# A change to a kernel

A Trainium2 kernel in raw Bass. Each change is traced through the code before it is run; then its result is given, and at the end why.

## The inputs

From the reference program:

~~~python
kernel_name = 'mk_flamingo_gated_d2_seqx_r4_393e32'
~~~

The reference program's inputs, by name, type and shape:

~~~text
x: float32 [2, 512, 256]
ctx_1024: float32 [2, 1024, 256]
mask_BxS2_ff1: float32 [2, 1024]
mask_BxS2_ik0: int32 [2, 1024]
g_xattn: float32 [2]
g_ffn: float32 [2]
L0_xattn_cos: float32 [1024, 32]
L0_xattn_sin: float32 [1024, 32]
L0_xattn_ln_lat_g: float32 [256]
L0_xattn_ln_lat_b: float32 [256]
L0_xattn_ln_ctx_g: float32 [256]
L0_xattn_ln_ctx_b: float32 [256]
L0_xattn_Wq: float32 [256, 1024]
L0_xattn_Wkv: float32 [256, 2048]
L0_xattn_Wo: float32 [1024, 256]
L0_xattn_bo: float32 [256]
L0_ffn_clip_x: float32 [1]
L0_ffn_clip_down: float32 [1]
L0_ffn_w_gate: float32 [704, 256]
L0_ffn_w_up: float32 [704, 256]
L0_ffn_w_down: float32 [256, 704]
L1_xattn_Wq: float32 [256, 256]
L1_xattn_bq: float32 [256]
L1_xattn_Wk: float32 [256, 256]
L1_xattn_bk: float32 [256]
L1_xattn_Wv: float32 [256, 256]
L1_xattn_bv: float32 [256]
L1_xattn_Wo: float32 [256, 256]
L1_xattn_bo: float32 [256]
L1_ffn_kernel: float32 [256, 256]
L1_ffn_bias: float32 [256]
L1_ffn_a: float32 [256, 16]
L1_ffn_b: float32 [16, 256]
~~~

## The kernel

This version passes the check below. Parts that the changes do not touch are left out, as marked.

~~~python
from contextlib import ExitStack
import concourse.bass as bass
from concourse import mybir
F32 = mybir.dt.float32
F32R = mybir.dt.float32r
BF16 = mybir.dt.bfloat16
I32 = mybir.dt.int32
ALU = mybir.AluOpType
ACT = mybir.ActivationFunctionType
AX = mybir.AxisListType
ABSMAX = bass.bass_isa.ReduceOp.absmax
P = 128
D = 256
KC = D // P
NB = 2
S = 512
SK = 1024
QT = S // P
KT = SK // P
NT = NB * QT
CT = NB * KT
TOK = NB * S
CTOK = NB * SK
H0 = 16
DH0 = 64
INNER = H0 * DH0
PAIRS = H0 // 2
# ... lines 28 to 30 left out
FF = 704
FT = -(-FF // P)
# ... lines 33 to 40 left out
def f32(ap):
    return ap.bitcast(F32)
class Steps:
    def __init__(self, engine, semaphore):
        self.engine, self.semaphore, self.count = engine, semaphore, 0
# ... lines 46 to 58 left out
def allocate(nc, ctx, tag):
    def sb(name, shape, dt=F32):
        return ctx.enter_context(nc.sbuf_tensor(f"{tag}_{name}", shape, dt))
    def ps(name, shape, dt=F32):
        return ctx.enter_context(nc.psum_tensor(f"{tag}_{name}", shape, dt))
    def sem(name):
        return ctx.enter_context(nc.semaphore(f"{tag}_{name}"))
# ... lines 66 to 68 left out
        last = steps.step(dve.bn_stats(stats[:, t, :], x[:, t, :]))
    steps.done(last)
    for t in range(tiles):
        last = steps.step(dve.bn_aggr(mv[:, t, :], stats[:, t, :]))
# ... lines 73 to 77 left out
        last = steps.step(dve.tensor_scalar(y[:, t, :], x[:, t, :], mv[:, t, 0:1], rstd[:, t:t + 1],
                                            ALU.subtract, ALU.mult))
    steps.done(last)
def prepare(nc, A, K):
    with ExitStack() as ctx:
        sb, ps, sem = allocate(nc, ctx, "prep")
# ... lines 84 to 89 left out
        w_rows = sb("w_rows", [P, 2, KC, D])
# ... lines 91 to 98 left out
        values = sb("values", [P, 3, S])
# ... lines 100 to 106 left out
        tr = [ps(f"tr{i}", [P, S]) for i in range(4)]
# ... lines 108 to 111 left out
        s_rows = sem("rows")
        s_tr, s_evac, s_split = sem("tr"), sem("evac"), sem("split")
# ... lines 114 to 117 left out
        chunks = ([("cos", h) for h in range(2)] + [("sin", h) for h in range(2)]
                  + [("w", m) for m in range(2)]
                  + [("raw", (k, c)) for k in range(KC) for c in range(CT // 4)]
                  + [("ctx", (k, c)) for k in range(KC) for c in range(CT // 4)]
                  + [("lat", (k, c)) for k in range(KC) for c in range(NT // 4)])
# ... lines 123 to 131 left out
        block = ctx.enter_context(nc.Block())
# ... lines 133 to 157 left out
        def _(act):
# ... lines 159 to 178 left out
            for c, (kind, index) in enumerate(chunks):
# ... lines 180 to 190 left out
                else:
# ... lines 192 to 194 left out
                    act.activation(destination(kind, index)[0], tr[c % 4][:, :], ACT.Identity,
                                   bias=ln_b[:, i, k:k + 1], scale=ln_g[:, i, k:k + 1]).then_inc(s_evac, 1)
# ... lines 197 to 204 left out
        @block.gpsimd
        def _(pool):
            pool.memset(K["ident"][:, :], 0.0).then_inc(s_ident0, 1)
            pool.memset(K["ones"][:, :], 1.0)
            pool.wait_ge(s_ident0, 1)
            pool.affine_select(out=K["ident"][:, :], in_=K["ident"][:, :], compare_op=ALU.not_equal, fill=1.0,
                               base=0, pattern=[[-1, P]], channel_multiplier=1).then_inc(s_ident, 1)
        @block.vector
        def _(dve):
            steps = Steps(dve, s_dve)
            dve.wait_ge(s_load["rot"], 32)
            for q in range(4):
                steps.step(dve.tensor_copy(rot_quad[:, 0, :, q, :], rot_rows[:, 0]))
                last = steps.step(dve.tensor_scalar(rot_quad[:, 1, :, q, :], rot_rows[:, 1],
                                                    1.0 if q % 2 == 0 else -1.0, None, ALU.mult))
            steps.done(last)
            dve.sem_inc(s_rows, 1)
            dve.wait_ge(s_load["ctx"], 32)
            layer_norm_statistics(dve, None, steps, ctx_rows, CT, stats, mv, rstd, s_var, s_std)
            dve.wait_ge(s_std, 1)
            layer_norm_rows(dve, steps, ctx_rows, ctx_norm, CT, mv, rstd)
            dve.sem_inc(s_rows, 1)
            dve.wait_ge(s_load["x"], 32)
            for n, (src, dst) in enumerate(((K["x"], x_norm), (x_norm, x_norm))):
                layer_norm_statistics(dve, None, steps, src, NT, stats, mv, rstd, s_var, s_std)
                dve.wait_ge(s_std, n + 2)
                layer_norm_rows(dve, steps, src, dst, NT, mv, rstd)
            dve.sem_inc(s_rows, 1)
            dve.wait_ge(s_load["mask"], 32)
            steps.step(dve.tensor_scalar(bias[:, :], verse[:, :], 0.0, VERSE_BIAS, ALU.is_gt, ALU.mult))
# ... lines 235 to 238 left out
            dve.tensor_tensor(bias_lo, bias[:, :], f32(bias_hi), ALU.subtract).then_inc(s_bias, 1)
            for c, (kind, index) in enumerate(chunks):
                if kind not in split_kinds:
                    continue
                slot, hi, lo = destination(kind, index)
                dve.wait_ge(s_evac, c + 1)
                steps.link(dve.tensor_copy(hi, slot))
                dve.tensor_tensor(lo, slot, f32(hi), ALU.subtract).then_inc(s_split, 1)
# ... lines 247 to 255 left out
            for j in range(CT // 2):
                dve.wait_ge(s_vmm, j + 1)
                for i in range(2):
                    last = dve.tensor_tensor(K["v1"][:, 2 * j + i, :], tr[2 + j % 2][:, i * D:(i + 1) * D],
# ... lines 260 to 262 left out
        def _(pe):
            pe.wait_ge(s_ident, 1)
            for c, (kind, index) in enumerate(chunks):
# ... lines 266 to 273 left out
                for i in range(4):
                    if kind in ("cos", "sin"):
                        src = rot_quad[:, 0 if kind == "cos" else 1, 4 * index + i].rearrange("p q d -> p (q d)")
                    elif kind == "w":
                        src = w_rows[:, index, i % 2, (i // 2) * P:(i // 2 + 1) * P]
                    else:
                        k, g = index
                        rows = {"raw": ctx_rows, "ctx": ctx_norm, "lat": x_norm}[kind]
                        src = rows[:, 4 * g + i, k * P:(k + 1) * P]
# ... lines 283 to 302 left out
def attend_rotary(nc, A, K):
    with ExitStack() as ctx:
        sb, ps, sem = allocate(nc, ctx, "rot")
        w_rows = sb("w_rows", [P, KC, 3, P])
        w_hi = sb("w_hi", [P, KC, 2, P], F32R)
        w_lo = sb("w_lo", [P, KC, 2, P], F32R)
        w_v = sb("w_v", [P, KC, P])
        keys = [[sb(f"keys{b}{h}", [P, SK], F32R) for h in range(2)] for b in range(2)]
        q_hi = [[sb(f"q_hi{b}{h}", [P, S], F32R) for h in range(2)] for b in range(2)]
        q_lo = [[sb(f"q_lo{b}{h}", [P, S], F32R) for h in range(2)] for b in range(2)]
        values = [sb(f"values{b}", [P, KT, P]) for b in range(2)]
# ... lines 314 to 319 stand in the diff
        k_hi = sb("k_hi", [P, SK], F32R)
        k_lo = sb("k_lo", [P, SK], F32R)
# ... lines 322 to 352 stand in the diff
                cols = bass.ts(pair, P)
# ... lines 354 to 360 stand in the diff
                    for src, dst in ((qs_hi, q_hi), (qs_lo, q_lo)):
# ... lines 362 to 389 stand in the diff
        def _(pe):
# ... lines 391 to 413 stand in the diff
                        at = b * SK + ((chunk - 3) * 4 + t) * P
                        for k in range(KC):
                            mm = pe.matmul(out[:, t * P:(t + 1) * P], K["ctxT"][:, k, at:at + P], w_v[:, k, :],
                                           start=k == 0, stop=k == KC - 1)
                mm.then_inc(s_proj, 1)
            def score(n, b, kt):
                u = KT * n + kt
                pe.wait_ge(s_exp, u + 1)
                for h in range(2):
                    k_tile = keys[b][h][:, kt * P:(kt + 1) * P]
                    out = scores[kt % 2][:, h * S:(h + 1) * S]
                    pe.matmul(out, k_tile, q_hi[b][h][:, :], start=True, stop=False)
                    mm = pe.matmul(out, k_tile, q_lo[b][h][:, :], start=False, stop=True)
# ... lines 427 to 578 stand in the diff
                    u = KT * n + kt
# ... lines 580 to 670 stand in the diff
            for t in range(NT):
                dve.wait_ge(s_mm, t + 1)
                if t >= 2:
                    dve.wait_ge(s_out, t - 1)
                dve.tensor_tensor(part[:, t % 2, :], mm_ps[t % 2][:, :], bo[:, :], ALU.add).then_inc(s_part, 1)
                dve.wait_ge(s_part, t + 1)
                dve.scalar_tensor_tensor(out=K["x"][:, t, :], in0=part[:, t % 2, :], scalar=K["gates"][:, 0:1],
                                         in1=K["x"][:, t, :], op0=ALU.mult, op1=ALU.add).then_inc(s_out, 1)
def feed_quantised(nc, A, K):
    with ExitStack() as ctx:
        sb, ps, sem = allocate(nc, ctx, "ffq")
        w_rows = [sb("gate_rows", [P, FT, D]), sb("up_rows", [P, FT, D]), sb("down_rows", [P, KC, FF])]
# ... lines 683 to 705 left out
        part = sb("part", [P, 2, D])
        tr = [ps(f"tr{i}", [P, 2 * S], BF16) for i in range(2)]
        gu = [[ps(f"gu{i}{j}", [P, S]) for j in range(2)] for i in range(2)]
        mm_ps = [ps(f"mm{i}", [P, D]) for i in range(2)]
        s_w = [sem(f"w{i}") for i in range(3)]
        s_dve, s_var, s_std = sem("dve"), sem("var"), sem("std")
        s_wint, s_xint, s_hint = sem("wint"), sem("xint"), sem("hint")
        s_tr, s_evac, s_diag, s_bcast = sem("tr"), sem("evac"), sem("diag"), sem("bcast")
# ... lines 714 to 716 left out
        s_mm, s_part, s_out, s_zero = sem("mm"), sem("part"), sem("out"), sem("zero")
# ... lines 718 to 721 left out
        chunks = w_chunks + x_chunks
        def rows_of(t):
            return P if t < FT - 1 else FLAST
        block = ctx.enter_context(nc.Block())
        @block.sync
        def _(sp):
            for i, w in enumerate((A["w_gate"], A["w_up"])):
                sp.dma_start(w_rows[i][:, 0:FT - 1, :], w[0:(FT - 1) * P, :].rearrange("(t p) d -> p t d", p=P)) \
                    .then_inc(s_w[i], 16)
                sp.dma_start(w_rows[i][0:FLAST, FT - 1, :], w[(FT - 1) * P:FF, :]).then_inc(s_w[i], 16)
            sp.dma_start(w_rows[2][:, :, :], A["w_down"].rearrange("(o p) i -> p o i", p=P)).then_inc(s_w[2], 16)
        @block.gpsimd
        def _(pool):
            for i, part in enumerate((w_rows[0][FLAST:P, FT - 1, :], w_rows[1][FLAST:P, FT - 1, :],
                                      hidden[FLAST:P, FT - 1, :], h_max[:, :, :], w_int[2][:, :, FF:FT * P])):
                pool.memset(part, 0.0).then_inc(s_zero, 1)
                pool.wait_ge(s_zero, i + 1)
            for n, dst in enumerate((XMAX, HMAX)):
                pool.wait_ge(s_amax, n + 1)
                pool.partition_all_reduce(small[:, dst:dst + 1], small[:, 8 + n:9 + n], P, ABSMAX).then_inc(s_all, 1)
# ... lines 742 to 778 left out
            steps.link(dve.tensor_copy(ident_bf[:, :], K["ident"][:, :]))
# ... lines 780 to 795 left out
                dve.tensor_scalar(diag[:, o, :], K["ident"][:, :], w_scale[:, 2, o:o + 1], None, ALU.mult) \
# ... lines 797 to 904 left out
        sb, ps, sem = allocate(nc, ctx, "q2")
        x_norm = sb("x_norm", [P, NT, D])
        x_t = sb("x_t", [P, KC, TOK])
        w_rows = sb("w_rows", [P, KC, D])
# ... lines 909 to 916 left out
        tr = [ps(f"tr{i}", [P, S]) for i in range(4)]
        mm_ps = [ps(f"mm{i}", [P, S]) for i in range(2)]
        s_w, s_dve, s_var, s_std, s_rows = sem("w"), sem("dve"), sem("var"), sem("std"), sem("rows")
        s_tr, s_evac, s_mm, s_q, s_split, s_out = sem("tr"), sem("evac"), sem("mm"), sem("q"), sem("split"), sem("out")
        chunks = [("w", 0)] + [("x", (k, b)) for b in range(NB) for k in range(KC)]
        block = ctx.enter_context(nc.Block())
        @block.sync
        def _(sp):
            sp.dma_start(w_rows[:, :, :], A["wq1"].rearrange("(o p) i -> p o i", p=P)).then_inc(s_w, 16)
            sp.dma_start(bq[:, :], A["bq1"].rearrange("(k p) -> p k", p=P), allow_slow_non_contiguous=True).then_inc(s_w, 16)
            for j in range(KC * NB):
                b, o = j // KC, j % KC
                sp.wait_ge(s_split, j + 1)
                for part, dram in ((q_hi, K["queries_hi"]), (q_lo, K["queries_lo"])):
                    sp.dma_start(dram[o * P:(o + 1) * P, b * S:(b + 1) * S], f32(part[:, j, :])).then_inc(s_out, 16)
            sp.wait_ge(s_out, 32 * KC * NB)
# ... lines 933 to 959 left out
        def _(act):
            act.wait_ge(s_var, 1)
            act.activation(rstd[:, :], rstd[:, :], ACT.Sqrt).then_inc(s_std, 1)
            for c, (kind, index) in enumerate(chunks):
                act.wait_ge(s_tr, c + 1)
                if kind == "w":
                    dst = w_t[:, :, :].rearrange("p k o -> p (k o)")
                else:
                    k, b = index
                    dst = x_t[:, k, b * S:(b + 1) * S]
                act.activation(dst, tr[c % 4][:, :], ACT.Copy).then_inc(s_evac, 1)
# ... lines 971 to 988 left out
def attend_masked(nc, A, K):
    SMALL = 96
    HALVES = 2 * QT * 4
    AHEAD = 4
    with ExitStack() as ctx:
        sb, ps, sem = allocate(nc, ctx, "msk")
        keys = [sb(f"keys{b}", [P, 4, SK], F32R) for b in range(2)]
        queries = [sb(f"queries{b}", [P, 4, S], F32R) for b in range(2)]
        max_queries = [sb(f"max_queries{b}", [SMALL, 4, S], F32R) for b in range(2)]
        values = [sb(f"values{b}", [P, KT, 4, 2, DH1]) for b in range(2)]
        probs = [sb(f"probs{i}", [P, 2 * S]) for i in range(4)]
# ... lines 1000 to 1003 left out
        out_t = sb("out_t", [P, S])
        rden = sb("rden", [P, QT, 4])
        scores = [ps(f"scores{i}", [P, 2 * S]) for i in range(2)]
        half_ps = [ps(f"half{i}", [P, S]) for i in range(2)]
        acc = ps("acc", [P, S])
        aux = ps("aux", [P, S])
# ... lines 1010 to 1014 left out
            sem("half"), sem("red"), sem("max"), sem("neg_hi"), sem("neg"), sem("turn_max"), sem("neg_t"),
            sem("negdma"))
        s_scores, s_exp, s_av, s_values = sem("scores"), sem("exp"), sem("av"), sem("values")
        s_out_t, s_turned, s_rden, s_norm = sem("out_t"), sem("turned"), sem("rden"), sem("norm")
        parts = (("keys_hi", "queries_hi"), ("keys_hi", "queries_lo"), ("keys_lo", "queries_hi"),
                 ("keys_lo", "queries_lo"))
        block = ctx.enter_context(nc.Block())
# ... lines 1022 to 1087 left out
            def attend(n, b, kt):
                pe.wait_ge(s_exp, 16 * n + 2 * kt + 2 + 2)
                for h in range(4):
                    mm = pe.matmul(acc[32 * h:32 * h + 32, :],
                                   values[b][:, kt, h, :, :].rearrange("p a d -> p (a d)"),
                                   probs[(2 * kt + h // 2) % 4][:, (h % 2) * S:(h % 2 + 1) * S],
                                   start=kt == 0, stop=kt == KT - 1)
                mm.then_inc(s_av, 1)
# ... lines 1096 to 1182 left out
            def section(quad, b, more):
                n = 2 * quad + b
                if more:
                    stage_values(quad + b, 1 - b, 8 * n + 2)
# ... lines 1187 to 1211 left out
            def normalise(n, quad, b):
                dve.wait_ge(s_turned, n + 2)
                dve.wait_ge(s_norm, n + 1)
                turned = aux[:, :].rearrange("p (t h c) -> p t h c", t=QT, h=4)
                dve.reciprocal(rden[:, :, :], turned[:, :, :, DH1]).then_inc(s_rden, 1)
                dve.wait_ge(s_rden, n + 1)
                for qt in range(QT):
                    last = dve.tensor_tensor(
                        K["attn_rows"][:, b * QT + qt, :].rearrange("p (g h d) -> p g h d", h=4, d=DH1)[:, quad],
                        turned[:, qt, :, 0:DH1], rden[:, qt, :].unsqueeze(2).to_broadcast([P, 4, DH1]), ALU.mult)
                last.then_inc(s_norm, 1)
            def section(quad, b, more):
                n = 2 * quad + b
                if more:
                    for j in range(HALVES):
                        reduce_half(n + 1, j)
                    negate_max(n + 1)
                normalise(n, quad, b)
            each_section(dve, section)
def finish(nc, A, K):
    with ExitStack() as ctx:
        sb, ps, sem = allocate(nc, ctx, "fin")
        w_rows = sb("w_rows", [P, KC, D])
        w_t = sb("w_t", [P, KC, D])
        rows_t = sb("rows_t", [P, KC, TOK])
        bo = sb("bo", [P, D])
# ... lines 1238 to 1242 left out
        part = sb("part", [P, 2, D])
# ... lines 1244 to 1250 left out
        tr = [ps(f"tr{i}", [P, S]) for i in range(4)]
        mm_ps = [ps(f"mm{i}", [P, D]) for i in range(2)]
        low = [ps(f"low{i}", [RANK, S]) for i in range(2)]
        s_w, s_kern, s_load, s_dve, s_var, s_std, s_rows = (
            sem("w"), sem("kern"), sem("load"), sem("dve"), sem("var"), sem("std"), sem("rows"))
        s_tr, s_evac, s_mm, s_part, s_out = sem("tr"), sem("evac"), sem("mm"), sem("part"), sem("out")
        s_low, s_low_t, s_amax, s_all, s_wint, s_store = (
            sem("low"), sem("low_t"), sem("amax"), sem("all"), sem("wint"), sem("store"))
        chunks = [("w", (0, 0))] + [("attn", (k, b)) for b in range(NB) for k in range(KC)] \
            + [("x", (k, b)) for b in range(NB) for k in range(KC)]
        block = ctx.enter_context(nc.Block())
        @block.sync
        def _(sp):
            sp.dma_start(w_rows[:, :, :], A["wo1"].rearrange("(o p) i -> p o i", p=P)).then_inc(s_w, 16)
            sp.dma_start(kern[:, :, :], A["kern"].rearrange("(k p) n -> p k n", p=P)).then_inc(s_kern, 16)
            sp.dma_start(bo[:, :], A["bo1"].partition_broadcast(P)).then_inc(s_load, 16)
            sp.dma_start(ff_bias[:, :], A["ff_bias"].partition_broadcast(P)).then_inc(s_load, 16)
            sp.dma_start(lora_a[:, :, :], A["lora_a"].rearrange("(k p) n -> p k n", p=P)).then_inc(s_load, 16)
            sp.dma_start(lora_b[:, :], A["lora_b"]).then_inc(s_load, 16)
            for t in range(NT):
                sp.wait_ge(s_out, NT + t + 1)
                sp.dma_start(A["out"][t // QT, (t % QT) * P:(t % QT + 1) * P, :], y[:, t, :]).then_inc(s_store, 16)
            sp.wait_ge(s_store, 16 * NT)
        @block.gpsimd
        def _(pool):
            pool.wait_ge(s_amax, 1)
            pool.partition_all_reduce(small[:, 1:2], small[:, 0:1], P, ABSMAX).then_inc(s_all, 1)
        @block.tensor
        def _(pe):
            def turn(c):
                kind, (k, b) = chunks[c]
                if c >= 4:
                    pe.wait_ge(s_evac, c - 3)
                for i in range(4):
                    if kind == "w":
                        src = w_rows[:, i % 2, (i // 2) * P:(i // 2 + 1) * P]
                    else:
                        src = (K["attn_rows"] if kind == "attn" else x_norm)[:, b * QT + i, k * P:(k + 1) * P]
                    mm = pe.transpose(tr[c % 4][:, i * P:(i + 1) * P], src, K["ident"][:, :])
                mm.then_inc(s_tr, 1)
# ... lines 1291 to 1321 left out
        def _(act):
            def evacuate(c):
                kind, (k, b) = chunks[c]
                act.wait_ge(s_tr, c + 1)
                if kind == "w":
                    dst = w_t[:, :, :].rearrange("p k o -> p (k o)")
                else:
                    dst = (rows_t if kind == "attn" else x_t)[:, k, b * S:(b + 1) * S]
# ... lines 1330 to 1340 left out
        def _(dve):
# ... lines 1342 to 1352 left out
            dve.sem_inc(s_wint, 1)
            dve.wait_ge(s_load, 64)
            def residual(t, bias, gate, dst):
                j = t if gate == 1 else NT + t
                dve.wait_ge(s_mm, j + 1)
                if j >= 2:
                    dve.wait_ge(s_out, j - 1)
                dve.tensor_tensor(part[:, t % 2, :], mm_ps[t % 2][:, :], bias[:, :], ALU.add).then_inc(s_part, 1)
                dve.wait_ge(s_part, j + 1)
                dve.scalar_tensor_tensor(out=dst[:, t, :], in0=part[:, t % 2, :], scalar=K["gates"][:, gate:gate + 1],
                                         in1=K["x"][:, t, :], op0=ALU.mult, op1=ALU.add).then_inc(s_out, 1)
            for t in range(NT):
                residual(t, bo, 1, K["x"])
            dve.wait_ge(s_out, NT)
# ... lines 1367 to 1369 left out
            dve.sem_inc(s_rows, 1)
            for t in range(NT):
                residual(t, ff_bias, 3, y)
def gated_cross_attention(nc, A):
    with ExitStack() as ctx:
        K = {}
        for name, shape, dt in (("x", [P, NT, D], F32), ("gates", [P, 4], F32), ("clips", [P, 2], F32),
# ... lines 1377 to 1383 stand in the diff
                                    ("latT_hi", [P, KC, TOK], F32R), ("latT_lo", [P, KC, TOK], F32R),
                                    ("cosT", [P, SK], F32), ("sinT", [P, SK], F32)):
                K[name] = first.enter_context(nc.sbuf_tensor(f"first_{name}", shape, dt))
            prepare(nc, A, K)
# ... lines 1388 to 1391 left out
        with nc.sbuf_tensor("kept_attn_rows", [P, NT, D], F32) as attn_rows:
# ... lines 1393 to 1419 left out
~~~

## The check

Each version is built for the chip and then run in the instruction-level simulator with its race detector on. The run must end, and the outputs must be finite and agree with the reference within bounds. A version can fail by a data race, a semaphore race, a deadlock, NaN or inf, wrong values, a read of memory that it has not written, or a refusal by the build. The simulator fills memory that was never written with NaN and refuses most reads of bytes that still belong to an earlier tile.

## Change 1, to the kernel above

~~~diff
--- before.py
+++ after.py
@@ -314,6 +314,7 @@
         probs = [sb(f"probs{i}", [P, 2 * S]) for i in range(4)]
         sum_first = sb("sum_first", [P, 2 * S])
         sum_last = sb("sum_last", [P, 2 * S])
+        swapped = sb("swapped", [P, 2, S])
         rot_a = sb("rot_a", [P, S])
         rot_b = sb("rot_b", [P, S])
         rot_k = sb("rot_k", [P, 2, S])
@@ -322,31 +323,36 @@
         qs_hi = sb("qs_hi", [P, S], F32R)
         qs_lo = sb("qs_lo", [P, S], F32R)
         out_t = sb("out_t", [P, S])
-        rden = sb("rden", [P, QT * 2])
-        out_rows = [sb(f"out_rows{b}", [P, QT, P]) for b in range(2)]
+        rden = sb("rden", [P, S])
+        out_n = [sb(f"out_n{b}", [P, S]) for b in range(2)]
         scores = [ps(f"scores{i}", [P, 2 * S]) for i in range(2)]
         proj = [ps(f"proj{i}", [P, S]) for i in range(2)]
         acc = ps("acc", [P, S])
-        aux = ps("aux", [P, S])
-        s_w, s_wsplit = sem("w"), sem("wsplit")
+        den = ps("den", [P, S])
+        s_w, s_wsplit_hi, s_wsplit = sem("w"), sem("wsplit_hi"), sem("wsplit")
         s_proj = sem("proj")
-        s_qhi, s_rotk, s_khi = sem("qhi"), sem("rotk"), sem("khi")
-        s_proj_dve, s_proj_act = sem("proj_dve"), sem("proj_act")
-        s_rot = sem("rot")
-        s_qs, s_ks = sem("qs"), sem("ks")
-        s_qdma, s_kdma = sem("qdma"), sem("kdma")
+        s_swap, s_turn_a, s_turn, s_rotk, s_khi = sem("swap"), sem("turn_a"), sem("turn"), sem("rotk"), sem("khi")
+        s_qhi, s_qs, s_ks = sem("qhi"), sem("qs"), sem("ks")
+        s_values = sem("values")
+        s_qdma, s_kdma = sem("qdma"), [sem(f"kdma{c}") for c in range(2)]
         s_scores, s_exp, s_clip = sem("scores"), sem("exp"), sem("clip")
         s_sum_first, s_sum_last, s_av = sem("sum_first"), sem("sum_last"), sem("av")
-        s_out_t, s_den, s_rden, s_turned, s_norm = sem("out_t"), sem("den"), sem("rden"), sem("turned"), sem("norm")
+        s_out_t, s_den, s_rden, s_norm = sem("out_t"), sem("den"), sem("rden"), sem("norm")
         s_store = [sem(f"store{b}") for b in range(NB)]
-        s_wsplit_hi = sem("wsplit_hi")
+        SUMS = 5
         block = ctx.enter_context(nc.Block())
         def each_section(engine, section):
-            with engine.Fori(0, PAIRS - 1) as pair:
+            for b in range(NB):
+                section(0, b, True)
+            with engine.Fori(1, PAIRS - 1) as pair:
                 for b in range(NB):
                     section(pair, b, True)
             for b in range(NB):
                 section(PAIRS - 1, b, b == 0)
+        def is_first(pair, b):
+            return isinstance(pair, int) and pair == 0 and b == 0
+        def is_last_pair(pair):
+            return isinstance(pair, int) and pair == PAIRS - 1
         @block.sync
         def _(sp):
             def load_weights(pair):
@@ -354,7 +360,7 @@
                 for m, w in enumerate((A["wq"], A["wkv"][:, 0:INNER], A["wkv"][:, INNER:2 * INNER])):
                     sp.dma_start(w_rows[:, :, m, :], w.rearrange("(k p) n -> p k n", p=P)[:, :, cols]) \
                         .then_inc(s_w, 16)
-            def spread(n, parity):
+            def spread_queries(n, parity):
                 sp.wait_ge(s_qs, n + 1)
                 for h in range(2):
                     rows = slice(h * DH0, (h + 1) * DH0)
@@ -362,28 +368,38 @@
                         for half in range(2):
                             sp.dma_start(f32(dst[parity][h][half * DH0:(half + 1) * DH0, :]), f32(src[rows, :])) \
                                 .then_inc(s_qdma, 16)
-                sp.wait_ge(s_ks, 2 * n + 2)
+            def spread_keys(n, parity, c):
+                pos = slice(c * S, (c + 1) * S)
+                sp.wait_ge(s_ks, 2 * n + c + 1)
                 for h in range(2):
                     rows = slice(h * DH0, (h + 1) * DH0)
                     for half, src in enumerate((k_hi, k_lo)):
-                        sp.dma_start(f32(keys[parity][h][half * DH0:(half + 1) * DH0, :]), f32(src[rows, :])) \
-                            .then_inc(s_kdma, 16)
+                        sp.dma_start(f32(keys[parity][h][half * DH0:(half + 1) * DH0, pos]), f32(src[rows, pos])) \
+                            .then_inc(s_kdma[c], 16)
+            def store_output(n, pair, b):
+                sp.wait_ge(s_norm, n + 1)
+                sp.dma_start(K["attended_t"][bass.ts(pair, P), b * S:(b + 1) * S], out_n[b][:, :]) \
+                    .then_inc(s_store[b], 16)
             for b in range(NB):
                 sp.sem_inc(s_store[b], 16)
             load_weights(0)
-            spread(0, 0)
+            spread_queries(0, 0)
+            for c in range(2):
+                spread_keys(0, 0, c)
             def section(pair, b, more):
                 n = 2 * pair + b
-                if more and b == 0:
+                if b == 0 and not is_last_pair(pair):
                     sp.wait_ge(s_wsplit, pair + 1)
-                    if not isinstance(pair, int):
-                        load_weights(pair + 1)
+                    load_weights(pair + 1)
                 if more:
-                    spread(n + 1, 1 - b)
-                sp.wait_ge(s_norm, n + 2)
-                sp.dma_start(K["attended"].rearrange("(t p) c -> p t c", p=P)[:, b * QT:(b + 1) * QT, bass.ts(pair, P)],
-                             out_rows[b][:, :, :]).then_inc(s_store[b], 16)
+                    spread_queries(n + 1, 1 - b)
+                if not is_first(pair, b):
+                    store_output(n - 1, pair - 1 + b, 1 - b)
+                if more:
+                    for c in range(2):
+                        spread_keys(n + 1, 1 - b, c)
             each_section(sp, section)
+            store_output(2 * PAIRS - 1, PAIRS - 1, 1)
             for b in range(NB):
                 sp.wait_ge(s_store[b], 16 * PAIRS + 16)
         @block.tensor
@@ -391,23 +407,18 @@
             def project(n, b, chunk):
                 out = proj[(b + chunk) % 2]
                 if chunk < 2:
-                    pe.wait_ge(s_proj_act, 2 * n + 1 + chunk)
+                    pe.wait_ge(s_values, 2 * n + 1 + chunk)
                 elif chunk == 2:
                     pe.wait_ge(s_qs, n + 1)
                 else:
-                    pe.wait_ge(s_proj_dve, 2 * n + chunk - 2)
-                if chunk == 0:
-                    passes = [(w, x, k) for w, x in ((w_hi, K["latT_hi"]), (w_hi, K["latT_lo"]), (w_lo, K["latT_hi"]))
-                              for k in range(KC)]
+                    pe.wait_ge(s_swap, 2 * n + chunk - 2)
+                    pe.wait_ge(s_turn_a, 2 * n + chunk - 2)
+                if chunk < 3:
+                    at = b * S if chunk == 0 else b * SK + (chunk - 1) * S
+                    x_hi, x_lo = (K["latT_hi"], K["latT_lo"]) if chunk == 0 else (K["ctxT_hi"], K["ctxT_lo"])
+                    passes = [(w, x, k) for w, x in ((w_hi, x_hi), (w_hi, x_lo), (w_lo, x_hi)) for k in range(KC)]
                     for i, (w, x, k) in enumerate(passes):
-                        mm = pe.matmul(out[:, :], w[:, k, 0, :], x[:, k, b * S:(b + 1) * S],
-                                       start=i == 0, stop=i == len(passes) - 1)
-                elif chunk < 3:
-                    at = b * SK + (chunk - 1) * S
-                    passes = [(w, x, k) for w, x in ((w_hi, K["ctxT_hi"]), (w_hi, K["ctxT_lo"]), (w_lo, K["ctxT_hi"]))
-                              for k in range(KC)]
-                    for i, (w, x, k) in enumerate(passes):
-                        mm = pe.matmul(out[:, :], w[:, k, 1, :], x[:, k, at:at + S],
+                        mm = pe.matmul(out[:, :], w[:, k, min(chunk, 1), :], x[:, k, at:at + S],
                                        start=i == 0, stop=i == len(passes) - 1)
                 else:
                     for t in range(4):
@@ -427,152 +438,169 @@
                 mm.then_inc(s_scores, 1)
             def attend(n, b, kt):
                 pe.wait_ge(s_clip, KT * n + kt + 1)
+                if kt == 0:
+                    pe.wait_ge(s_values, 2 * n + 4)
+                    pe.wait_ge(s_out_t, n + 1)
                 for h in range(2):
                     rows = slice(h * DH0, (h + 1) * DH0)
                     mm = pe.matmul(acc[rows, :], values[b][:, kt, rows], probs[kt % 4][:, h * S:(h + 1) * S],
                                    start=kt == 0, stop=kt == KT - 1)
                 mm.then_inc(s_av, 1)
-            pe.sem_inc(s_turned, 1)
+            def denominators(n):
+                pe.wait_ge(s_norm, n + 1)
+                for i, part in enumerate((sum_first, sum_last)):
+                    pe.wait_ge((s_sum_first, s_sum_last)[i], (SUMS * (n + 2), n + 2)[i])
+                    for h in range(2):
+                        mm = pe.matmul(den[h * DH0:(h + 1) * DH0, :], K["ones"][:, 0:DH0], part[:, h * S:(h + 1) * S],
+                                       start=i == 0, stop=i == 1)
+                mm.then_inc(s_den, 1)
             pe.sem_inc(s_den, 1)
             pe.wait_ge(s_wsplit, 1)
             for chunk in range(5):
                 project(0, 0, chunk)
             def section(pair, b, more):
                 n = 2 * pair + b
-                at_step = {0: (0,), 1: (1,), 3: (2,), 4: (3,)}
                 pe.wait_ge(s_qdma, 16 * 8 * (n + 1))
-                pe.wait_ge(s_kdma, 16 * 4 * (n + 1))
-                pe.wait_ge(s_proj_act, 2 * n + 4)
-                pe.wait_ge(s_out_t, n + 1)
                 for kt in range(KT):
+                    if kt % 4 == 0:
+                        pe.wait_ge(s_kdma[kt // 4], 16 * 4 * (n + 1))
                     score(n, b, kt)
-                    if more:
-                        if kt == 0 and b == 1:
+                    if more and 2 <= kt < 7:
+                        if kt == 2 and b == 1:
                             pe.wait_ge(s_wsplit, pair + 2)
-                        for chunk in at_step.get(kt, ()):
-                            project(n + 1, 1 - b, chunk)
+                        project(n + 1, 1 - b, kt - 2)
                     if kt >= 2:
                         attend(n, b, kt - 2)
-                attend(n, b, KT - 2)
-                attend(n, b, KT - 1)
-                if more:
-                    project(n + 1, 1 - b, 4)
-                pe.wait_ge(s_sum_first, 3 * n + 3)
-                pe.wait_ge(s_sum_last, 3 * n + 6)
-                pe.wait_ge(s_norm, n + 1)
-                for qt in range(QT):
-                    for h in range(2):
-                        at = h * S + qt * P
-                        for i, part in enumerate((sum_first, sum_last)):
-                            mm = pe.matmul(aux[:, qt * 2 + h:qt * 2 + h + 1], part[:, at:at + P], K["ones"][:, 0:1],
-                                           start=i == 0, stop=i == 1)
-                mm.then_inc(s_den, 1)
-                pe.wait_ge(s_rden, n + 1)
-                pe.wait_ge(s_out_t, n + 2)
-                for qt in range(QT):
-                    mm = pe.transpose(aux[:, qt * P:(qt + 1) * P], out_t[:, qt * P:(qt + 1) * P], K["ident"][:, :])
-                mm.then_inc(s_turned, 1)
+                    elif not is_first(pair, b):
+                        attend(n - 1, 1 - b, KT - 2 + kt)
+                        if kt == 1:
+                            denominators(n - 1)
             each_section(pe, section)
+            for kt in (KT - 2, KT - 1):
+                attend(2 * PAIRS - 1, 1, kt)
+            denominators(2 * PAIRS - 1)
         @block.scalar
         def _(act):
             act.sem_inc(s_exp, 2)
-            act.sem_inc(s_proj_act, 2)
+            act.sem_inc(s_values, 2)
             act.sem_inc(s_out_t, 1)
             def queries_hi(n, b, first=False):
                 act.wait_ge(s_proj, 5 * n + 1)
                 if not first:
                     act.wait_ge(s_qdma, 16 * 8 * n)
                 act.activation(qs_hi[:, :], proj[b][:, :], ACT.Copy).then_inc(s_qhi, 1)
+            def swap_keys(n, b, c, first=False):
+                act.wait_ge(s_proj, 5 * n + 2 + c)
+                if not first:
+                    act.wait_ge(s_turn, 2 * n + c - 1)
+                for q in range(4):
+                    src, dst = slice(32 * (q ^ 1), 32 * (q ^ 1) + 32), slice(32 * q, 32 * q + 32)
+                    last = act.activation(swapped[dst, c, :], proj[(b + 1 + c) % 2][src, :], ACT.Copy)
+                last.then_inc(s_swap, 1)
             def values_out(n, b, c):
                 act.wait_ge(s_proj, 5 * n + 4 + c)
                 act.activation(values[b][:, 4 * c:4 * c + 4, :].rearrange("p t d -> p (t d)"),
-                               proj[(b + 3 + c) % 2][:, :], ACT.Copy).then_inc(s_proj_act, 1)
+                               proj[(b + 3 + c) % 2][:, :], ACT.Copy).then_inc(s_values, 1)
+            def output_out(n):
+                act.wait_ge(s_av, KT * n + KT + 4)
+                act.wait_ge(s_norm, n + 1)
+                act.activation(out_t[:, :], acc[:, :], ACT.Copy).then_inc(s_out_t, 1)
             queries_hi(0, 0, first=True)
-            values_out(0, 0, 0)
-            values_out(0, 0, 1)
+            for c in range(2):
+                swap_keys(0, 0, c, first=True)
+            for c in range(2):
+                values_out(0, 0, c)
             def section(pair, b, more):
                 n = 2 * pair + b
                 for kt in range(KT):
                     u = KT * n + kt
                     act.wait_ge(s_scores, u + 1)
                     act.wait_ge(s_av, u + 1)
-                    if kt >= 4:
-                        act.wait_ge(s_sum_first, 3 * n + (1, 1, 2, 3)[kt - 4])
+                    if kt in (2, 3):
+                        act.wait_ge(s_sum_last, n + 1)
                     else:
-                        act.wait_ge(s_sum_last, 3 * n + (1, 1, 2, 3)[kt])
+                        act.wait_ge(s_sum_first, SUMS * n + {0: 4, 1: 5, 4: 6, 5: 6, 6: 7, 7: 8}[kt])
                     act.activation(probs[kt % 4][:, :], scores[kt % 2][:, :], ACT.Exp, scale=DH0 ** -0.5) \
                         .then_inc(s_exp, 1)
-                    if more and kt == 0:
-                        queries_hi(n + 1, 1 - b)
-                    if more and kt == 5:
-                        values_out(n + 1, 1 - b, 0)
-                act.wait_ge(s_av, KT * n + KT + 4)
-                act.wait_ge(s_turned, n + 1)
-                act.activation(out_t[:, :], acc[:, :], ACT.Copy).then_inc(s_out_t, 1)
-                if more:
-                    values_out(n + 1, 1 - b, 1)
+                    if kt == 1 and not is_first(pair, b):
+                        output_out(n - 1)
+                    if more:
+                        if kt == 2:
+                            queries_hi(n + 1, 1 - b)
+                        elif kt in (3, 4):
+                            swap_keys(n + 1, 1 - b, kt - 3)
+                        elif kt in (5, 6):
+                            values_out(n + 1, 1 - b, kt - 5)
             each_section(act, section)
+            output_out(2 * PAIRS - 1)
         @block.gpsimd
         def _(pool):
             pool.sem_inc(s_av, 4)
+            pool.sem_inc(s_sum_first, SUMS)
             def section(pair, b, more):
                 n = 2 * pair + b
-                for kt in range(1, 4):
+                for kt in range(1, SUMS + 1):
                     pool.wait_ge(s_clip, KT * n + kt + 1)
                     if kt == 1:
                         pool.wait_ge(s_den, n + 1)
                         pool.tensor_tensor(sum_first[:, :], probs[0][:, :], probs[1][:, :], ALU.add) \
                             .then_inc(s_sum_first, 1)
                     else:
-                        pool.wait_ge(s_sum_first, 3 * n + kt - 1)
-                        pool.tensor_tensor(sum_first[:, :], sum_first[:, :], probs[kt][:, :], ALU.add) \
+                        pool.wait_ge(s_sum_first, SUMS * (n + 1) + kt - 1)
+                        pool.tensor_tensor(sum_first[:, :], sum_first[:, :], probs[kt % 4][:, :], ALU.add) \
                             .then_inc(s_sum_first, 1)
             each_section(pool, section)
         @block.vector
         def _(dve):
-            dve.sem_inc(s_sum_last, 3)
+            dve.sem_inc(s_sum_last, 1)
             dve.sem_inc(s_norm, 1)
-            def split_weights(pair):
-                dve.wait_ge(s_w, 48 * (pair + 1))
-                dve.tensor_copy(w_v[:, :, :], w_rows[:, :, 2, :])
-                dve.tensor_copy(w_hi[:, :, :, :], w_rows[:, :, 0:2, :]).then_inc(s_wsplit_hi, 1)
-                dve.wait_ge(s_wsplit_hi, pair + 1)
-                dve.tensor_tensor(w_lo[:, :, :, :], w_rows[:, :, 0:2, :], f32(w_hi[:, :, :, :]), ALU.subtract) \
-                    .then_inc(s_wsplit, 1)
+            def split_weights(pair, step):
+                if step == 0:
+                    dve.wait_ge(s_w, 48 * (pair + 1))
+                    dve.tensor_copy(w_v[:, :, :], w_rows[:, :, 2, :])
+                    dve.tensor_copy(w_hi[:, :, :, :], w_rows[:, :, 0:2, :]).then_inc(s_wsplit_hi, 1)
+                else:
+                    dve.wait_ge(s_wsplit_hi, pair + 1)
+                    dve.tensor_tensor(w_lo[:, :, :, :], w_rows[:, :, 0:2, :], f32(w_hi[:, :, :, :]), ALU.subtract) \
+                        .then_inc(s_wsplit, 1)
             def queries_lo(n, b):
                 dve.wait_ge(s_qhi, n + 1)
                 dve.tensor_tensor(qs_lo[:, :], proj[b][:, :], f32(qs_hi[:, :]), ALU.subtract).then_inc(s_qs, 1)
-            def turn_keys(n, b, c, part, first=False):
+            def turn_keys(n, b, c, first=False):
                 pos = slice(c * S, (c + 1) * S)
-                chunk = proj[(b + 1 + c) % 2]
-                if part == 0:
-                    dve.wait_ge(s_proj, 5 * n + 2 + c)
-                    if not first or c > 0:
-                        dve.wait_ge(s_rotk, 2 * n + c)
-                    if not first:
-                        dve.wait_ge(s_ks, 2 * n + c - 1)
-                    dve.tensor_tensor(rot_a[:, :], chunk[:, :], K["cosT"][:, pos], ALU.mult)
-                for q in (0, 1) if part == 0 else (2, 3):
-                    src, dst = slice(32 * (q ^ 1), 32 * (q ^ 1) + 32), slice(32 * q, 32 * q + 32)
-                    last = dve.tensor_tensor(rot_b[dst, :], chunk[src, :], K["sinT"][src, pos], ALU.mult)
-                if part == 1:
-                    last.then_inc(s_proj_dve, 1)
-                    dve.wait_ge(s_proj_dve, 2 * n + c + 1)
-                    dve.tensor_tensor(rot_k[:, c, :], rot_a[:, :], rot_b[:, :], ALU.add).then_inc(s_rotk, 1)
-            def split_keys(n, c, first=False):
-                pos = slice(c * S, (c + 1) * S)
+                dve.wait_ge(s_proj, 5 * n + 2 + c)
+                if not first or c > 0:
+                    dve.wait_ge(s_rotk, 2 * n + c)
+                dve.tensor_tensor(rot_a[:, :], proj[(b + 1 + c) % 2][:, :], K["cosT"][:, pos], ALU.mult) \
+                    .then_inc(s_turn_a, 1)
+                dve.wait_ge(s_swap, 2 * n + c + 1)
+                dve.tensor_tensor(rot_b[:, :], swapped[:, c, :], K["sinT"][:, pos], ALU.mult).then_inc(s_turn, 1)
+                dve.wait_ge(s_turn, 2 * n + c + 1)
+                if not first:
+                    dve.wait_ge(s_ks, 2 * n + c - 1)
+                dve.tensor_tensor(rot_k[:, c, :], rot_a[:, :], rot_b[:, :], ALU.add).then_inc(s_rotk, 1)
                 dve.wait_ge(s_rotk, 2 * n + c + 1)
-                if c == 0 and not first:
-                    dve.wait_ge(s_kdma, 16 * 4 * n)
+                if not first:
+                    dve.wait_ge(s_kdma[c], 16 * 4 * n)
                 dve.tensor_copy(k_hi[:, pos], rot_k[:, c, :]).then_inc(s_khi, 1)
                 dve.wait_ge(s_khi, 2 * n + c + 1)
                 dve.tensor_tensor(k_lo[:, pos], rot_k[:, c, :], f32(k_hi[:, pos]), ALU.subtract).then_inc(s_ks, 1)
-            split_weights(0)
+            def invert(n, part):
+                dve.wait_ge(s_den, n + 2)
+                half = slice(part * S // 2, (part + 1) * S // 2)
+                if part == 0:
+                    dve.wait_ge(s_norm, n + 1)
+                dve.reciprocal(rden[:, half], den[:, half]).then_inc(s_rden, 1)
+            def normalise(n, pair, b):
+                dve.wait_ge(s_out_t, n + 2)
+                dve.wait_ge(s_rden, 2 * n + 2)
+                dve.wait_ge(s_store[b], 16 * pair + 16)
+                dve.tensor_tensor(out_n[b][:, :], out_t[:, :], rden[:, :], ALU.mult).then_inc(s_norm, 1)
+            for step in range(2):
+                split_weights(0, step)
             queries_lo(0, 0)
             for c in range(2):
-                turn_keys(0, 0, c, 0, first=True)
-                turn_keys(0, 0, c, 1, first=True)
-                split_keys(0, c, first=True)
+                turn_keys(0, 0, c, first=True)
             def section(pair, b, more):
                 n = 2 * pair + b
                 for kt in range(KT):
@@ -580,91 +608,56 @@
                     slot = probs[kt % 4]
                     dve.wait_ge(s_exp, u + 3)
                     dve.tensor_scalar(slot[:, :], slot[:, :], EXP_HI, EXP_LO, ALU.min, ALU.max).then_inc(s_clip, 1)
-                    if kt >= 5:
-                        dve.wait_ge(s_clip, u + 1)
-                        if kt == 5:
-                            dve.wait_ge(s_den, n + 1)
-                            dve.tensor_tensor(sum_last[:, :], probs[0][:, :], probs[1][:, :], ALU.add) \
-                                .then_inc(s_sum_last, 1)
-                        else:
-                            dve.wait_ge(s_sum_last, 3 * n + kt - 6 + 4)
-                            dve.tensor_tensor(sum_last[:, :], sum_last[:, :], slot[:, :], ALU.add) \
-                                .then_inc(s_sum_last, 1)
-                    if more:
-                        if kt == 1:
-                            queries_lo(n + 1, 1 - b)
-                        if kt in (2, 4):
-                            if kt == 4:
-                                split_keys(n + 1, 0)
-                            turn_keys(n + 1, 1 - b, kt // 2 - 1, 0)
-                        if kt in (3, 5):
-                            turn_keys(n + 1, 1 - b, kt // 2 - 1, 1)
-                        if kt == 6:
-                            split_keys(n + 1, 1)
-                dve.wait_ge(s_den, n + 2)
-                dve.wait_ge(s_norm, n + 1)
-                dve.reciprocal(rden[:, :], aux[:, 0:2 * QT]).then_inc(s_rden, 1)
-                dve.wait_ge(s_rden, n + 1)
-                dve.wait_ge(s_turned, n + 2)
-                dve.wait_ge(s_store[b], 16 * pair + 16)
-                dve.tensor_tensor(out_rows[b][:, :, :].rearrange("p t (h d) -> p (t h) d", h=2),
-                                  aux[:, :].rearrange("p (t h d) -> p (t h) d", t=QT, h=2),
-                                  rden[:, :].unsqueeze(2).to_broadcast([P, 2 * QT, DH0]), ALU.mult) \
-                    .then_inc(s_norm, 1)
-                if more and b == 0 and not isinstance(pair, int):
-                    dve.wait_ge(s_proj, 5 * n + 10)
-                    split_weights(pair + 1)
+                    if kt < 2 and b == 1 and more:
+                        if kt == 0:
+                            dve.wait_ge(s_proj, 5 * n + 5)
+                        split_weights(pair + 1, kt)
+                    if kt in (2, 3) and not is_first(pair, b):
+                        invert(n - 1, kt - 2)
+                    if kt == 2 and more:
+                        queries_lo(n + 1, 1 - b)
+                    if kt == 3 and not is_first(pair, b):
+                        normalise(n - 1, pair - 1 + b, 1 - b)
+                    if kt in (4, 5) and more:
+                        turn_keys(n + 1, 1 - b, kt - 4)
+                dve.wait_ge(s_clip, KT * n + KT)
+                dve.wait_ge(s_den, n + 1)
+                dve.tensor_tensor(sum_last[:, :], probs[2][:, :], probs[3][:, :], ALU.add).then_inc(s_sum_last, 1)
             each_section(dve, section)
+            n = 2 * PAIRS - 1
+            for part in range(2):
+                invert(n, part)
+            normalise(n, PAIRS - 1, 1)
 def project_first(nc, A, K):
     with ExitStack() as ctx:
         sb, ps, sem = allocate(nc, ctx, "wo0")
-        rows = sb("rows", [P, NT, INNER])
         rows_t = sb("rows_t", [P, INNER // P, TOK])
         w = sb("w", [P, INNER // P, D])
         bo = sb("bo", [P, D])
         part = sb("part", [P, 2, D])
-        tr = [ps(f"tr{i}", [P, S]) for i in range(4)]
         mm_ps = [ps(f"mm{i}", [P, D]) for i in range(2)]
-        s_w, s_bo, s_rows = sem("w"), sem("bo"), [sem(f"rows{t}") for t in range(NT)]
-        s_tr, s_evac, s_mm, s_part, s_out = sem("tr"), sem("evac"), sem("mm"), sem("part"), sem("out")
-        chunks = [(b, i) for b in range(NB) for i in range(INNER // P)]
+        s_w, s_bo, s_rows = sem("w"), sem("bo"), [sem(f"rows{i}") for i in range(4)]
+        s_mm, s_part, s_out = sem("mm"), sem("part"), sem("out")
         block = ctx.enter_context(nc.Block())
         @block.sync
         def _(sp):
-            for t in range(NT):
-                sp.dma_start(rows[:, t, :], K["attended"][t * P:(t + 1) * P, :]).then_inc(s_rows[t], 16)
             sp.dma_start(w[:, :, :], A["wo"].rearrange("(i p) n -> p i n", p=P)).then_inc(s_w, 16)
+            for i in range(4):
+                at = slice(i * TOK // 4, (i + 1) * TOK // 4)
+                sp.dma_start(rows_t[:, :, at], K["attended_t"].rearrange("(i p) t -> p i t", p=P)[:, :, at]) \
+                    .then_inc(s_rows[i], 16)
             sp.dma_start(bo[:, :], A["bo"].partition_broadcast(P)).then_inc(s_bo, 16)
         @block.tensor
         def _(pe):
-            def turn(c):
-                b, i = chunks[c]
-                if c >= 4:
-                    pe.wait_ge(s_evac, c - 3)
-                for t in range(QT):
-                    if i == 0:
-                        pe.wait_ge(s_rows[b * QT + t], 16)
-                    mm = pe.transpose(tr[c % 4][:, t * P:(t + 1) * P], rows[:, b * QT + t, i * P:(i + 1) * P],
-                                      K["ident"][:, :])
-                mm.then_inc(s_tr, 1)
-            def product(t):
-                pe.wait_ge(s_evac, INNER // P * (t // QT + 1))
+            pe.wait_ge(s_w, 16)
+            for t in range(NT):
+                pe.wait_ge(s_rows[t // 2], 16)
                 if t >= 2:
                     pe.wait_ge(s_part, t - 1)
                 for i in range(INNER // P):
                     mm = pe.matmul(mm_ps[t % 2][:, :], rows_t[:, i, t * P:(t + 1) * P], w[:, i, :],
                                    start=i == 0, stop=i == INNER // P - 1)
                 mm.then_inc(s_mm, 1)
-            for c in range(len(chunks)):
-                turn(c)
-            pe.wait_ge(s_w, 16)
-            for t in range(NT):
-                product(t)
-        @block.scalar
-        def _(act):
-            for c, (b, i) in enumerate(chunks):
-                act.wait_ge(s_tr, c + 1)
-                act.activation(rows_t[:, i, b * S:(b + 1) * S], tr[c % 4][:, :], ACT.Copy).then_inc(s_evac, 1)
         @block.vector
         def _(dve):
             dve.wait_ge(s_bo, 16)
@@ -1377,7 +1370,7 @@
                                 ("ident", [P, P], F32), ("ones", [P, P], F32), ("v1", [P, CT, D], F32)):
             K[name] = ctx.enter_context(nc.sbuf_tensor(f"kept_{name}", shape, dt))
         for name, shape in (("keys_hi", [D, CTOK]), ("keys_lo", [D, CTOK]), ("queries_hi", [D, TOK]),
-                            ("queries_lo", [D, TOK]), ("attended", [TOK, INNER]), ("key_bias", [NB, 2, 4, SK])):
+                            ("queries_lo", [D, TOK]), ("attended_t", [INNER, TOK]), ("key_bias", [NB, 2, 4, SK])):
             K[name] = nc.dram_tensor(f"scratch_{name}", shape, F32, kind="Internal").ap()
         with ExitStack() as first:
             for name, shape, dt in (("ctxT", [P, KC, CTOK], F32), ("ctxT_hi", [P, KC, CTOK], F32R), ("ctxT_lo", [P, KC, CTOK], F32R),
~~~

### Trace

1. Hunks in order.
- Buffers: `swapped` [P,2,S] is added, `rden` becomes [P,S], `out_n[2]` replaces `out_rows`, and PSUM `den` replaces `aux`.
- Semaphores: `s_swap`, `s_turn_a`, `s_turn` and `s_values` are new, and `s_kdma` becomes a pair.
- `each_section` peels pair 0. Output work for section n-1 moves into section n.
- sync: `spread` is split in two, and `store_output` writes `attended_t`.
- PE: `denominators` uses a ones matrix, and attends for kt 6 and 7 are deferred.
- ACT: `swap_keys` and `output_out` are added. Pool: five sums per section. DVE: new `turn_keys`, `invert` and `normalise`.
- `project_first`: reads transposed rows directly, and its transposes go.
- Scratch: `attended_t` is [INNER, TOK].

2. Space. PSUM holds scores 2×2 banks, proj 2, `acc` 1 and `den` 1, which is 8 banks of 2 KiB and fits. SBUF gains 4096 bytes for `swapped` and 2048-32 bytes for `rden`; `out_n` has the size of `out_rows`. The growth is small.

3. Could the start deadlock? `s_values` starts at 2, so project chunks 0 and 1 pass at 1 and 2. Chunk 2 waits `s_qs` 1, which follows ACT `queries_hi(0)`. Chunk 3 waits `s_swap` 1 and `s_turn_a` 1, both fed by chunk 1. Chunk 4 waits 2 of each, fed by chunk 2. `spread_queries(0,0)` brings `s_qdma` to 128 and `spread_keys` brings each `s_kdma` to 64, the values section 0 asks for. The prologue completes.

4. Probs slots. ACT kt 4 and 5 wait `s_sum_first` 5n+6, reached after pool adds slots 0 and 1 (the count starts at 5). kt 6 and 7 wait 5n+7 and 5n+8 for slots 2 and 3. The next section's kt 0 and 1 wait 5n'+4 and 5n'+5, the adds of kt 4 and 5 in section n'-1. kt 2 and 3 wait `s_sum_last` n'+1, the DVE add of slots 2 and 3. `s_av` u+1 with start 4 means that attend u-4 is done. All slot reuse is ordered.

5. A middle section, n=5, b=1. PE kt 1 does attend(4,7), then `denominators(4)`, which waits `s_norm` 5. The count starts at 1 and `normalise(m)` makes it m+2, so 5 means `normalise(3)`, which follows `invert(3, 1)`, the last reader of the earlier `den`. `s_sum_first` 30 and `s_sum_last` 6 are section 4's totals. ACT `output_out(4)` waits `s_av` 8·4+12=44, which is 4 plus 40 attends, and `s_norm` 5. DVE kt 2 and 3 invert on `s_den` 6, which is 1 plus five denominators. `normalise(4)` then waits `s_out_t` 6 and `s_rden` 10. These agree and form no cycle. PE kt 5 (chunk 3) waits on DVE kt 4, whose exp needs score 4 and attend 0, both issued earlier.

6. Key and query buffers. `spread_keys(n+1)` waits `s_ks`, which DVE raises at kt 4 or 5 of section n, after scores of section n, hence after scores of n-1 that used the same parity. `spread_queries(n+1)` waits `s_qs` n+2, raised at kt 2. `k_hi` is overwritten after `s_kdma[c]` 64n, i.e. the previous spread of that half. `swapped` half c is refilled after `s_turn` 2n+c-1, the previous multiply. Closed by these waits.

7. The store of `out_n`. Does its wait mean that this section's `normalise` is done? The line is `sp.wait_ge(s_norm, n + 1)`. DVE begins with `dve.sem_inc(s_norm, 1)`, and `normalise(n)` raises it once, so `normalise(n)` done is n+2. The removed code had `sp.wait_ge(s_norm, n + 2)`. The new wait is one short.

8. First trip: section n=1 calls `store_output(0, 0, 0)`, waiting `s_norm` 1, met by the opening increment. Does an earlier sync wait cover it? `spread_queries(2, 0)` just before waits `s_qs` 3. That is raised by `queries_lo(2, 0)` in DVE section 1 at kt 2. `normalise(0, 0, 0)` runs at kt 3, after a further clip and `invert(0,1)`. So nothing orders the DVE write of `out_n[0]` before the DMA that reads it. `normalise` waits `s_store[0]` 16, also the opening increment, so the write is not held behind the read either.

9. Middle trip: section 5 stores n=4 on `s_norm` 5, set by `normalise(3)`, with `s_qs` 7 raised at kt 2 of section 5. `normalise(4)` comes at kt 3, so again it is unordered. Last trip: `store_output(15, 7, 1)` waits 16, set by `normalise(14)`. The final `normalise(15)` makes it 17, which no store waits for. The same race repeats.

10. On the first trip the DMA could also fetch `out_n[0]` before any write. Whether it does depends on the DMA issue time against the clip; the lack of order holds on every schedule.

11. Rotary sign. Previously `rot_b[dst]` was `chunk[src] * sinT[src]`; now it is `swapped[dst] * sinT[dst]`. `prepare` still writes sin with `1.0 if q % 2 == 0 else -1.0`, and src is q^1, so each product changes sign. The keys turn the opposite way, which gives finite but wrong values. The evacuation of `sinT` is left out, but both versions read the same table.

12. `project_first`: `K["attended_t"]` viewed as p i t matches the `w` view `(i p) n`. Each load of 256 tokens covers two tiles, `s_rows[t // 2]`. The removed transpose waits go with the removed buffers. `bo` keeps `s_bo`.

13. Ranking. The unordered DVE write and DMA read of `out_n` are met in the second section and hold on every schedule. The flipped sine would show only at the final comparison, and a fetch before any write depends on timing. The forecast is that the race detector reports a data race on `out_n`.

Verdict before the run: it fails with a data race (chance of passing: 2 in 100).

### Result

The version failed with a data race.

~~~text
PsumBankConflict: PSUM bank conflict (core 0): Activation READ(rot_proj1) and the earlier DVE READ(rot_proj1) both use PSUM bank 5, partitions 32-63, and nothing orders them: the earlier instruction is DVE instruction #176 and engine Activation is only synchronized with DVE instructions through #174.
Prior Instruction I-2292 : DVE TensorTensor wait:S[rot_proj]>=2 out=[dt.float32@rot_rot_a_set:[[512, 128], [1, 512]]] in=[dt.float32@rot_proj1_set:[[512, 128], [1, 512]], dt.float32@first_cosT_set:[[1024, 128], [1, 512]]] op=AluOpType.mult  update:S[rot_turn_a]++1
Current Instruction I-1700 : ACT Activation wait:S[rot_proj]>=2 out=[dt.float32@rot_swapped_set:[[1024, 32], [1, 512]]] in=[dt.float32@rot_proj1_set+16384:[[512, 32], [1, 512]], 0, 1, 0] func=ActivationFunctionType.Copy 
~~~

## Trying a fix

The message pairs two reads of `rot_proj1`, bank 5, partitions 32-63: DVE's `rot_a` multiply (instruction #176) and Activation's copy into `swapped`. Both wait only for `rot_proj` 2. That is n = 0, c = 0, where `proj[(b + 1 + c) % 2]` is `proj[1]`. Activation knows DVE only through #174, and the new `turn_keys` waits for `s_swap` after the multiply, so either read may come first. The new `swap_keys` brought this second reader. A repair must order the two reads; moving the existing `s_swap` wait above the multiply does so in every section and adds no semaphore. Steps 7 to 9 and 11 hold as well: the `out_n` store waits one count short, and `sinT` carries its signs on the source quadrants.

~~~diff
--- before.py
+++ after.py
@@ -217,5 +217,5 @@
                 steps.step(dve.tensor_copy(rot_quad[:, 0, :, q, :], rot_rows[:, 0]))
                 last = steps.step(dve.tensor_scalar(rot_quad[:, 1, :, q, :], rot_rows[:, 1],
-                                                    1.0 if q % 2 == 0 else -1.0, None, ALU.mult))
+                                                    -1.0 if q % 2 == 0 else 1.0, None, ALU.mult))
             steps.done(last)
             dve.sem_inc(s_rows, 1)
@@ -378,5 +378,5 @@
                             .then_inc(s_kdma[c], 16)
             def store_output(n, pair, b):
-                sp.wait_ge(s_norm, n + 1)
+                sp.wait_ge(s_norm, n + 2)
                 sp.dma_start(K["attended_t"][bass.ts(pair, P), b * S:(b + 1) * S], out_n[b][:, :]) \
                     .then_inc(s_store[b], 16)
@@ -572,7 +572,7 @@
                 if not first or c > 0:
                     dve.wait_ge(s_rotk, 2 * n + c)
+                dve.wait_ge(s_swap, 2 * n + c + 1)
                 dve.tensor_tensor(rot_a[:, :], proj[(b + 1 + c) % 2][:, :], K["cosT"][:, pos], ALU.mult) \
                     .then_inc(s_turn_a, 1)
-                dve.wait_ge(s_swap, 2 * n + c + 1)
                 dve.tensor_tensor(rot_b[:, :], swapped[:, c, :], K["sinT"][:, pos], ALU.mult).then_inc(s_turn, 1)
                 dve.wait_ge(s_turn, 2 * n + c + 1)
~~~

Every DVE read of a key chunk now follows Activation's four copies. `swap_keys` waits only for `s_proj` and the preceding section's `s_turn`, so no cycle forms. The store waits for 17 at n = 15, which the last `normalise` supplies. Flipping the table gives each destination quadrant its former source sign, and no other printed line reads `sinT`. The remaining risks are a use of that table in left-out lines and the SBUF total; both look small. Chance of passing: 87 in 100.

The patched version passed the check.

The pass confirms the three hunks together; none was tested alone, and the patched version was not run on a chip. Moving the `s_swap` wait cures the bank conflict. In the prologue it gives up the overlap of the `cosT` multiply with the ACT copies of the same chunk. The `s_proj` wait in `turn_keys` and the tensor engine's `s_swap` wait are now redundant, and could go. The forecast's worries about left-out uses of `sinT` and the SBUF total did not come true.

## Why change 1 failed

The deciding rule is in the message and in the Trainium skill's PSUM page: two engines on one bank and quadrant must be ordered, reads against reads included. Before the change only DVE read the key chunks, so there were no reads of them by two engines to order; ACT read the query and value chunks.

A chip could be harmed if the two reads overlap: one increment releases both engines, and the page reports status 1004 and wrong data for colliding ScalarE and VectorE reads. This kernel on a chip: not run.

The trace in hindsight. The forecast of failure was right, but by a wrong cause: steps 7 to 9 decided it with the `out_n` store.

Step 13 is false: "the race detector reports a data race on `out_n`"; it reported a PSUM bank conflict in the prologue, before any store. Step 3 followed chunk 1 to both readers but asked only about deadlock.

The store fault stands on recount: `normalise(n)` brings `s_norm` to n+2, and the store waits n+1. The sign flip of step 11 also recounts. The failing run reached neither, and the patched version mends both, so no run shows either fault by itself.

To carry over. When a change makes a second engine read a PSUM tile, list every engine that may then touch the same bank and 32-partition quadrant, and find the wait that orders each pair, even if all of them only read.
